# A change to a kernel

A Trainium2 kernel in raw Bass. Each change is traced through the code before it is run; then its result is given, and at the end why.

## The inputs

From the reference program:

~~~python
kernel_name = 'mk_decoder_postln_d1_seqx_r4_a0d5a2'
~~~

The reference program's inputs, by name, type and shape:

~~~text
x: float32 [4, 512, 512]
ctx_2048: float32 [4, 1024, 512]
mask_BxS2_bf1: bool [4, 1024]
L0_attn_q_proj: float32 [512, 512]
L0_attn_q_bias: float32 [512]
L0_attn_k_proj: float32 [512, 512]
L0_attn_k_bias: float32 [512]
L0_attn_v_proj: float32 [512, 512]
L0_attn_v_bias: float32 [512]
L0_attn_out_proj: float32 [512, 512]
L0_attn_out_bias: float32 [512]
L0_xattn_Wq: float32 [512, 512]
L0_xattn_Wk: float32 [512, 128]
L0_xattn_Wv: float32 [512, 128]
L0_xattn_Wo: float32 [512, 512]
L0_ffn_w_gate: float32 [2048, 512]
L0_ffn_w_up: float32 [2048, 512]
L0_ffn_w_down: float32 [512, 2048]
~~~

## The kernel

This version passes the check below. Parts that the changes do not touch are left out, as marked.

~~~python
import numpy as np
import concourse.bass as bass
from concourse import mybir
from contextlib import ExitStack
F32 = mybir.dt.float32
BF16 = mybir.dt.bfloat16
U8 = mybir.dt.uint8
ACT = mybir.ActivationFunctionType
ALU = mybir.AluOpType
AX = mybir.AxisListType
P = 128
B, S, D = 4, 512, 512
S2 = 1024
H, DH = 16, 32
G = 4
HPG = H // G
I = 2048
KT = D // P
NT = S // P
KVT = S2 // P
# ... lines 21 to 25 left out
def self_attention(nc, A, x_sb):
    with ExitStack() as ctx:
        def sb(name, shape, dt=F32):
            return ctx.enter_context(nc.sbuf_tensor("a_" + name, shape, dt))
        def sem(name):
            return ctx.enter_context(nc.semaphore("a_" + name))
# ... lines 32 to 45 left out
        den = sb("den", [P, H])
# ... lines 47 to 50 left out
        stats = sb("stats", [P, B, 6])
        mean = sb("mean", [P, B])
# ... lines 53 to 56 left out
        rstd = sb("rstd", [P, B])
# ... lines 58 to 83 left out
        def _(sp):
            sp.dma_start(w_qkv[:], A["w_qkv"].rearrange("(k p) n -> p k n", p=P)).then_inc(weights_in, 16)
            sp.dma_start(w_out[:], A["w_out"].rearrange("(k p) n -> p k n", p=P)).then_inc(weights_in, 16)
            with sp.Fori(0, NT - 1) as i:
# ... lines 88 to 91 left out
                sp.dma_start(xn[:], A["x_t"][bass.ds(i + 1, 1)].rearrange("o t b c -> t (o b) c")).then_inc(xn_in, 16)
        @block.gpsimd
        def _(pool):
            nc.gpsimd.memset(eps[:], EPS).then_inc(eps_set, 1)
        @block.scalar
        def _(act):
# ... lines 98 to 131 left out
            for b in range(B):
                act.wait_ge(t_done, B * (NT - 1) + b + 1)
                act.wait_ge(out_done, B * (NT - 1))
# ... lines 135 to 137 left out
        def _(pe):
# ... lines 139 to 147 left out
            def slot(i, n):
# ... lines 149 to 189 left out
        def _(dve):
            done = [0]
            start = [0]
            def link(ins):
                done[0] += 1
                ins.then_inc(step, 1)
                dve.wait_ge(step, start[0] + done[0])
            def count(ins, other):
                ins.then_inc(other, 1)
            def row(i, b, first=False):
                for w in range(3):
                    n = 3 * b + w
                    dve.wait_ge(qkv_done, 3 * B * i + n + 1)
                    nc.vector.tensor_tensor(qkv[:, w, b, :], ps_qkv[n % 4][:], b_qkv[:, w * D:(w + 1) * D],
                                            ALU.add).then_inc(qkv_taken, 1)
# ... lines 205 to 218 left out
                nc.vector.tensor_tensor(sc, sc, smax[:].unsqueeze(1).broadcast_to([P, n, H]),
                                        ALU.subtract).then_inc(score_ready, 1)
# ... lines 221 to 230 left out
                nc.vector.tensor_reduce(out=cx[:, b, :], in_=pr.rearrange("p n c -> p c n"), axis=AX.X,
                                        op=ALU.add).then_inc(ctx_ready, 1)
                dve.wait_ge(ctx_ready, B * i + b + 1)
            def norm(i):
                dve.wait_ge(xn_in, 16 * i + 16)
                for b in range(B):
                    dve.wait_ge(out_done, B * i + b + 1)
                    nc.vector.tensor_tensor(y[:, b, :], ps_o[b % 2][:], xn[:, b, :], ALU.add).then_inc(out_taken, 1)
                    dve.wait_ge(out_taken, B * i + b + 1)
                    link(nc.vector.tensor_tensor(y[:, b, :], y[:, b, :], b_out[:], ALU.add))
                    link(nc.vector.bn_stats(stats[:, b, :], y[:, b, :]))
                link(nc.vector.tensor_tensor(mean[:], stats[:, :, 1], stats[:, :, 4], ALU.add))
                link(nc.vector.tensor_tensor(dif[:], stats[:, :, 1], stats[:, :, 4], ALU.subtract))
                link(nc.vector.tensor_tensor(sq[:], dif[:], dif[:], ALU.mult))
                link(nc.vector.tensor_tensor(var[:], stats[:, :, 2], stats[:, :, 5], ALU.add))
                nc.vector.scalar_tensor_tensor(out=var[:], in0=sq[:], scalar=D / 4.0, in1=var[:], op0=ALU.mult,
                                               op1=ALU.add).then_inc(var_ready, 1)
                link(nc.vector.tensor_scalar(mean[:], mean[:], 0.5, None, ALU.mult))
                dve.wait_ge(std_done, i + 1)
                link(nc.vector.reciprocal(rstd[:], std[:]))
                for b in range(B):
                    link(nc.vector.tensor_scalar(
                        x_sb[:, bass.ds(B * i + b, 1), :].rearrange("p o c -> p (o c)"), y[:, b, :],
                        mean[:, b:b + 1], rstd[:, b:b + 1], ALU.subtract, ALU.mult))
# ... lines 255 to 259 left out
            def tile(i):
                row(i, 0)
                row(i, 1)
                norm(i - 1)
# ... lines 264 to 266 left out
            per = done[0]
            start0 = start[0] + per
            with dve.Fori(2, NT) as i:
                start[0] = start0 + (i - 2) * per
                done[0] = 0
                tile(i)
            start[0] = start0 + (NT - 2) * per
# ... lines 274 to 303 stand in the diff
def cross_attention(nc, A, x_sb):
    with ExitStack() as ctx:
        def sb(name, shape, dt=F32):
            return ctx.enter_context(nc.sbuf_tensor("c_" + name, shape, dt))
        def sem(name):
            return ctx.enter_context(nc.semaphore("c_" + name))
# ... lines 310 to 315 left out
        ones = sb("ones", [P, DH])
# ... lines 317 to 337 left out
        probs = sb("probs", [P, RING, 2 * S])
        acc = sb("acc", [P, HPG, S])
# ... lines 340 to 342 left out
        mx = sb("mx", [P, NT * HALF_HEADS])
# ... lines 344 to 346 left out
        stats = sb("stats", [P, NT, 6])
        mean = sb("mean", [P, NT])
# ... lines 349 to 352 left out
        rstd = sb("rstd", [P, NT])
# ... lines 354 to 356 left out
        ps_job = ctx.enter_context(nc.psum_tensor("c_ps_job", [P, S], F32))
# ... lines 358 to 370 left out
        summed = sem("summed")
        pv_done = sem("pv_done")
        pv_taken = sem("pv_taken")
        job_done = sem("job_done")
        job_taken = sem("job_taken")
# ... lines 376 to 379 left out
        group_ready = sem("group_ready")
        v_ready = sem("v_ready")
        var_ready = sem("var_ready")
# ... lines 383 to 401 stand in the diff
            sp.dma_start(wq[:], A["wq"].rearrange("(k p) n -> p k n", p=P)).then_inc(weights_in, 16)
            sp.dma_start(wk[:], A["wk"].rearrange("(k p) n -> p k n", p=P)).then_inc(weights_in, 16)
            sp.dma_start(wv[:], A["wv"].rearrange("(k p) n -> p k n", p=P)).then_inc(weights_in, 16)
            sp.dma_start(wo[:], A["wo"].rearrange("(k p) n -> p k n", p=P)).then_inc(weights_in, 16)
            def load(b):
                sp.dma_start(ctxT[:], A["ctxT"][bass.ds(b, 1)].rearrange("o (k p) s -> p (o k) s", p=P)).then_inc(ctx_in, 16)
                src = x_sb[:].rearrange("p (t b) d -> p t b d", b=B)[:, :, bass.ds(b, 1), :].rearrange("p t o d -> p t (o d)")
                sp.dma_start(xcur[:], src).then_inc(ctx_in, 16)
            def stack(b, half):
                for q_dst, k_dst, q_parts, k_parts, done in ((q1, k1, (q_hi, q_hi, q_mid), (k_hi, k_mid, k_hi), stack1_in),
                                                             (q2, k2, (q_mid, q_hi, q_lo), (k_mid, k_lo, k_hi), stack2_in)):
                    for r in range(3):
                        rows = slice(32 * r, 32 * r + 32)
                        for j in range(HPG):
                            dst = q_dst[rows, half].rearrange("p (g j) s -> p g j s", j=HPG)[:, :, j, :]
                            sp.dma_start(dst, q_parts[r][32 * j:32 * j + 32, 2 * half:2 * half + 2, :]).then_inc(done[half], 16)
                        for g in range(2):
                            at = 32 * (2 * half + g)
                            sp.dma_start(k_dst[rows, half, g, :], k_parts[r][at:at + 32, :]).then_inc(done[half], 16)
                    if q_dst is q1:
                        for g in range(2):
                            sp.dma_start(k1[96 + MASK_ROW:97 + MASK_ROW, half, g, :],
                                         mask_rows[bass.ds(b, 1), :]).then_inc(done[half], 16)
# ... lines 425 to 431 left out
            sp.dma_start(mask_rows, mask_b[:]).then_inc(mask_stored, 16)
            sp.wait_ge(mask_stored, 16)
            sp.wait_ge(split_ready, 6)
# ... lines 435 to 452 stand in the diff
                    sp.wait_ge(s_done, scores_before)
                stack(this, 1)
                sp.wait_ge(job_taken, rows_1)
                send_max(this, 1)
                if not last:
                    sp.wait_ge(s_done, scores_half)
                    sp.wait_ge(split_ready, parts_next)
# ... lines 460 to 496 stand in the diff
            act.dma_start(ident_b[:], A["ident_b"]).then_inc(consts_in, 16)
            act.dma_start(mask[:], A["mask"]).then_inc(consts_in, 16)
            act.dma_start(q1[96:128].rearrange("p a h s -> p (a h) s"), A["q_ext"]).then_inc(consts_in, 16)
# ... lines 500 to 502 left out
            def take(kind, n, at, after_copy=None, after_norms=None):
                act.wait_ge(job_done, at + 1)
                if kind == "T":
                    if n == 0 and after_norms is not None:
                        act.wait_ge(x_ready, NT * after_norms)
                    nc.scalar.copy(xT[:, :, n * P:(n + 1) * P],
                                   ps_job[:].rearrange("p (k t) -> p k t", k=KT)).then_inc(job_taken, 1)
                elif kind == "V":
                    if after_copy is not None:
                        act.wait_ge(v_ready, after_copy)
                    nc.scalar.copy(v_next[:, 4 * n:4 * n + 4, :],
                                   ps_job[:].rearrange("p (k c) -> p k c", k=4)).then_inc(job_taken, 1)
                elif kind == "ext":
                    nc.scalar.copy(mx_rows[:, n, :], ps_job[:].bitcast(BF16)[0:3 * HALF_HEADS, 0:S]).then_inc(job_taken, 1)
            def take_parts(b, kind, n, at):
                act.wait_ge(job_done, at + 1)
                s = n if kind == "Q" else G + n
                if not (isinstance(b, int) and b == 0 and s < 2):
                    act.wait_ge(split_ready, 6 * b + s - 1)
                scale = SCALE if kind == "Q" else 1.0
                hi = q_hi[:, n, :] if kind == "Q" else k_hi[:, n * S:(n + 1) * S]
                if s == 0 and not (isinstance(b, int) and b == 0):
                    act.wait_ge(stack2_in[1], S2_IN * b)
                    act.wait_ge(stack1_in[1], S1_IN * b)
# ... lines 527 to 546 stand in the diff
            for at, (kind, n, m) in enumerate(FIRST):
                if kind in ("Q", "K"):
                    take_parts(0, kind, n, at)
                else:
                    take(kind, n, at)
# ... lines 552 to 580 stand in the diff
                if not (isinstance(at, int) and at == 0):
                    pe.wait_ge(job_taken, at)
                if kind == "T":
                    if n == 0:
                        pe.wait_ge(ctx_in, CTX_IN * b + CTX_IN)
                    for k in range(KT):
                        i = nc.tensor.transpose(ps_job[:, k * P:(k + 1) * P], xcur[:, n, k * P:(k + 1) * P], ident[:])
                elif kind == "Q":
                    for k in range(KT):
                        i = nc.tensor.matmul(ps_job[:], wq[:, k, n * P:(n + 1) * P], xT[:, k, :], start=k == 0, stop=k == KT - 1)
                elif kind == "K":
                    for k in range(KT):
                        i = nc.tensor.matmul(ps_job[:], wk[:, k, :], ctxT[:, k, n * S:(n + 1) * S],
                                             start=k == 0, stop=k == KT - 1)
                elif kind == "V":
                    for t in range(4):
                        for k in range(KT):
                            i = nc.tensor.matmul(ps_job[:, t * P:(t + 1) * P], ctxT[:, k, (4 * n + t) * P:(4 * n + t + 1) * P],
                                                 wv[:, k, :], start=k == 0, stop=k == KT - 1)
                elif kind == "ext":
                    pe.wait_ge(mx_split_ready, (2 * b + 1) if n == 0 else 2 * b + 2)
                    for t in range(NT):
                        i = nc.tensor.transpose(ps_job[:].bitcast(BF16)[0:3 * HALF_HEADS, t * P:(t + 1) * P],
# ... lines 604 to 612 stand in the diff
                    for g in range(G):
                        i = nc.tensor.matmul(ps_job[:], cT[:, g, n * P:(n + 1) * P], wo[:, g, :], start=g == 0, stop=g == G - 1)
                i.then_inc(job_done, 1)
            def maxima(b, half, m):
                h, t, c = m // (2 * NT), m // 2 % NT, m % 2
                if m == 0:
                    pe.wait_ge(stack1_in[half], S1_IN * b + S1_IN)
                seq = 2 * MX * b + MX * half + m
                if m >= 2 or not (isinstance(b, int) and b == 0 and half == 0):
# ... lines 622 to 634 stand in the diff
                if kt == 0 and (u or not isinstance(b, int) or b):
                    pe.wait_ge(pv_taken, G * b + u)
                if kt == 0 and u == 0:
                    pe.wait_ge(v_ready, b + 1)
                for j in range(HPG):
                    i = nc.tensor.matmul(ps_pv[32 * j:32 * j + 32, :], v[:, kt, 32 * u:32 * u + 32],
# ... lines 641 to 647 stand in the diff
                    if n % (BLOCKS // 2) == 0:
                        pe.wait_ge(stack1_in[half], S1_IN * b + S1_IN)
                        pe.wait_ge(stack2_in[half], S2_IN * b + S2_IN)
                        pe.wait_ge(max_in[half], MAX_IN * b + MAX_IN)
                    if n >= 2 or not isinstance(b, int) or b:
                        pe.wait_ge(exp_done, BLOCKS * b + n - 1)
                    for jj in range(2):
                        h = (u % 2) * HPG + 2 * p + jj
                        nc.tensor.matmul(ps_s[n % 2][:, jj * S:(jj + 1) * S], k1[:, half, u % 2, kt * P:(kt + 1) * P],
                                         q1[:, half, h, :], start=True, stop=False)
                        i = nc.tensor.matmul(ps_s[n % 2][:, jj * S:(jj + 1) * S], k2[:, half, u % 2, kt * P:(kt + 1) * P],
                                             q2[:, half, h, :], start=False, stop=True)
# ... lines 660 to 668 stand in the diff
            for at, (kind, n, m) in enumerate(FIRST):
                do_job(0, kind, n, at)
# ... lines 671 to 680 stand in the diff
            def link(ins):
                done[0] += 1
                ins.then_inc(step, 1)
                dve.wait_ge(step, start[0] + done[0])
            def split(b, kind, n):
                s = n if kind == "Q" else G + n
# ... lines 687 to 700 stand in the diff
                dve.wait_ge(mx_done, seq + 1)
                nc.vector.tensor_reduce(out=mx_parts[:, t * HALF_HEADS + h, c:c + 1], in_=ps_mx[m % 2][:], axis=AX.X,
                                        op=ALU.max).then_inc(mx_taken, 1)
            def split_max(b, half, sent=None):
                seq = 2 * MX * b + MX * half
                dve.wait_ge(mx_taken, seq + MX)
                parts = mx_split[:]
                link(nc.vector.tensor_tensor(mx[:], mx_parts[:, :, 0], mx_parts[:, :, 1], ALU.max))
                if sent is not None:
                    dve.wait_ge(job_done, sent + 1)
                link(nc.vector.tensor_scalar(parts[:, :, 0], mx[:], -1.0, None, ALU.mult))
                link(nc.vector.scalar_tensor_tensor(out=mx_rest[:], in0=mx[:], scalar=-1.0, in1=parts[:, :, 0],
# ... lines 713 to 735 stand in the diff
                link(nc.vector.tensor_tensor(var[:], stats[:, :, 2], stats[:, :, 5], ALU.add))
# ... lines 737 to 767 stand in the diff
            nc.vector.tensor_scalar(mask_b[:], mask[:], -MASKED, MASKED, ALU.mult, ALU.add).then_inc(mask_ready, 1)
            for kind, n, m in FIRST:
                if kind in ("Q", "K"):
                    split(0, kind, n)
            for m in range(MX):
                maxima(0, 0, m)
# ... lines 774 to 789 stand in the diff
            return ctx.enter_context(nc.sbuf_tensor("w_" + name, shape, dt))
        def sem(name):
            return ctx.enter_context(nc.semaphore("w_" + name))
        N = D * I // P
        raw = sb("raw", [P, 2, N])
        ones = sb("ones", [P, P])
# ... lines 796 to 800 left out
        summed = sem("summed")
# ... lines 802 to 808 left out
        def _(sp):
# ... lines 810 to 815 left out
        def _(act):
            for m in range(3):
                act.wait_ge(raw_in[m], 16)
                nc.scalar.activation(w_sb[m][:], raw[:, m % 2, :], ACT.Abs, accum_out=total[:, m:m + 1]).then_inc(summed, 1)
        @block.tensor
        def _(pe):
            pe.wait_ge(ones_set, 1)
            for m in range(3):
                pe.wait_ge(summed, m + 1)
                if m:
                    pe.wait_ge(mean_ready, m)
                nc.tensor.matmul(ps[:, 0:1], ones[:], total[:, m:m + 1], start=True, stop=True).then_inc(totalled, 1)
        @block.vector
        def _(dve):
            nc.vector.memset(ones[:], 1.0).then_inc(ones_set, 1)
            for m in range(3):
# ... lines 832 to 840 left out
                nc.vector.tensor_scalar(w, w, -1.0, MAGIC, ALU.max, ALU.add).then_inc(biased, 1)
                dve.wait_ge(biased, m + 1)
                nc.vector.tensor_scalar(w_sb[m][:], w, MAGIC, None, ALU.subtract).then_inc(written, 1)
def feed_forward(nc, A, x_sb, w_sb, w_mean, out):
    with ExitStack() as ctx:
        def sb(name, shape, dt=F32):
            return ctx.enter_context(nc.sbuf_tensor("f_" + name, shape, dt))
        def sem(name):
            return ctx.enter_context(nc.semaphore("f_" + name))
# ... lines 850 to 887 left out
        stats = sb("stats", [P, 2, 6])
        mean = sb("mean", [P, 2])
# ... lines 890 to 892 left out
        rstd = sb("rstd", [P, 2])
# ... lines 894 to 896 left out
        ps_job = [ctx.enter_context(nc.psum_tensor(f"f_ps_job{n}", [P, D], F32)) for n in range(2)]
# ... lines 898 to 900 left out
        job_done = sem("job_done")
        job_taken = sem("job_taken")
# ... lines 903 to 934 left out
        def job_at(j, kind, n=0):
            return FILL + 8 * j - without_x(j) + place(j, kind, n)
        def taken_at(j, kind, n=0):
            return FILL + 7 * j - without_x(j) + place(j, kind, n)
        def bank(kind, n=0):
            return ps_job[BANK[kind][n]]
        @block.sync
        def _(sp):
# ... lines 943 to 954 left out
        def _(pool):
            def stages(j, p):
# ... lines 957 to 959 left out
                if not isinstance(j, int) or j >= 2:
                    pool.wait_ge(job_done, job_at(j - 2, "mixed", 3) + 1)
                for s in range(2):
# ... lines 963 to 967 left out
                    nc.gpsimd.tensor_tensor(dst[:, :, 0], src[:, :, 0], src[:, :, 1], ALU.add).then_inc(mix_p, 1)
                    nc.gpsimd.tensor_tensor(dst[:, :, 1], src[:, :, 0], src[:, :, 1], ALU.subtract).then_inc(mix_p, 1)
# ... lines 970 to 973 left out
                def link(ins):
                    n[0] += 1
                    ins.then_inc(rstd_step, 1)
                    pool.wait_ge(rstd_step, SMALL * j + n[0])
# ... lines 978 to 992 left out
            def turn(i):
# ... lines 994 to 1002 left out
        def _(act):
            def take_x(j, p, at):
                act.wait_ge(job_done, at + 1)
                if not isinstance(j, int) or j >= 2:
                    act.wait_ge(up_done, CH * (j - 1))
                nc.scalar.copy(xqT[:, p, :], bank("x")[:].bitcast(BF16)[:, 0:D]).then_inc(job_taken, 1)
# ... lines 1009 to 1015 left out
            def take_mixed(j):
                for n in range(4):
                    act.wait_ge(job_done, job_at(j, "mixed", n) + 1)
                    if n == 0 and (not isinstance(j, int) or j):
                        act.wait_ge(had_done, 4 * j)
                    nc.scalar.copy(hT[:, n * D:(n + 1) * D], bank("mixed", n)[:]).then_inc(job_taken, 1)
# ... lines 1022 to 1027 left out
            def take_y(j):
                for n in range(2):
                    act.wait_ge(job_done, job_at(j, "y", n) + 1)
                    if n == 0 and (not isinstance(j, int) or j):
                        act.wait_ge(job_done, job_at(j - 1, "down") + 1)
                    nc.scalar.copy(yqT[:, n * I // 2:(n + 1) * I // 2],
                                   bank("y", n)[:].bitcast(BF16)).then_inc(job_taken, 1)
            def turn(i):
# ... lines 1036 to 1054 left out
        def _(pe):
            def bank_free(j, kind, n=0):
# ... lines 1057 to 1059 left out
                elif (kind, n) == ("mixed", 0):
                    pe.wait_ge(job_taken, taken_at(j, "mixed", 0))
                else:
                    before = {("mixed", 2): ("mixed", 0), ("mixed", 3): ("mixed", 1), ("x", 0): ("mixed", 2),
                              ("y", 0): ("mixed", 3), ("y", 1): ("x", 0), ("down", 0): ("y", 0)}[kind, n]
                    if before == ("x", 0) and isinstance(j, int) and j + 3 >= TILES:
                        before = ("mixed", 2)
                    pe.wait_ge(job_taken, taken_at(j, *before) + 1)
            def transpose_x(j, p, segment=None):
# ... lines 1069 to 1071 left out
                elif j:
                    pe.wait_ge(job_taken, j)
# ... lines 1074 to 1076 left out
                i.then_inc(job_done, 1)
            def project(j, p, at):
                pe.wait_ge(job_taken, at + 1)
# ... lines 1080 to 1092 left out
            def hadamard(j, p):
                pe.wait_ge(mix_p, 4 * j + 4)
                for n in range(4):
# ... lines 1096 to 1100 left out
                    i.then_inc(job_done, 1)
# ... lines 1102 to 1104 left out
            def blocks(j, n):
                pe.wait_ge(job_taken, taken_at(j, "mixed", n) + 1)
# ... lines 1107 to 1112 left out
            def down(j):
                pe.wait_ge(yq_ready, j + 1)
                for n in range(2):
# ... lines 1116 to 1120 left out
                    i.then_inc(job_done, 1)
                bank_free(j, "down")
                for m in range(MI):
                    if m % (MI // 2) == 0:
                        pe.wait_ge(job_taken, taken_at(j, "y", m // (MI // 2)) + 1)
                    i = nc.tensor.matmul(bank("down")[:], yqT[:, m * P:(m + 1) * P], w_down[:, m, :],
                                         start=m == 0, stop=m == MI - 1)
                i.then_inc(job_done, 1)
            def turn(i):
# ... lines 1130 to 1145 left out
        def _(dve):
            done, start = [0], [0]
            def link(ins):
                done[0] += 1
                ins.then_inc(step, 1)
                dve.wait_ge(step, start[0] + done[0])
            def x_of(j):
                return x_sb[:, bass.ds(j, 1), :].rearrange("p o d -> p (o d)") if not isinstance(j, int) else x_sb[:, j, :]
            def quantize_x(j, p):
# ... lines 1155 to 1162 left out
                if not isinstance(j, int) or j >= 2:
                    dve.wait_ge(job_done, before_x(j))
                nc.vector.tensor_scalar(xq[:, p, :], x_rounded[:], MAGIC, 127.0, ALU.subtract, ALU.min).then_inc(xq_ready, 1)
# ... lines 1166 to 1180 left out
            def stages(j, p):
                for s in range(2):
# ... lines 1183 to 1185 left out
                    nc.vector.tensor_tensor(dst[:, :, 0], src[:, :, 0], src[:, :, 1], ALU.add).then_inc(mix_v, 1)
                    nc.vector.tensor_tensor(dst[:, :, 1], src[:, :, 0], src[:, :, 1], ALU.subtract).then_inc(mix_v, 1)
# ... lines 1188 to 1197 left out
            def quantize_y(j):
                dve.wait_ge(y_rounded_ready, j + 1)
                if not isinstance(j, int) or j:
                    dve.wait_ge(job_done, job_at(j - 1, "y", 1) + 1)
                nc.vector.tensor_scalar(yq[:], y_rounded[:], MAGIC, 127.0, ALU.subtract, ALU.min).then_inc(yq_ready, 1)
            def residual(j, p):
                dve.wait_ge(job_done, job_at(j, "down") + 1)
                if not isinstance(j, int) or j >= 2:
                    dve.wait_ge(res_ready, j - 1)
                nc.vector.scalar_tensor_tensor(out=z[:, p, :], in0=bank("down")[:], scalar=y_step[:, p:p + 1],
                                               in1=x_of(j), op0=ALU.mult, op1=ALU.add).then_inc(down_taken, 1)
                dve.wait_ge(down_taken, j + 1)
                nc.vector.bn_stats(stats[:, p, :], z[:, p, :]).then_inc(stats_ready, 1)
            def norm(j, p):
                dve.wait_ge(rstd_step, SMALL * j + SMALL)
                if not isinstance(j, int) or j >= 2:
                    dve.wait_ge(stored[p], (16 * ((j - p) // 2)) if isinstance(j, int) else 8 * (j - p))
                nc.vector.tensor_scalar(res[:, p, :], z[:, p, :], mean[:, p:p + 1], rstd[:, p:p + 1], ALU.subtract,
                                        ALU.mult).then_inc(res_ready, 1)
            def turn(i):
# ... lines 1218 to 1262 left out
def build(nc, A, out):
    with ExitStack() as ctx:
        x_sb = ctx.enter_context(nc.sbuf_tensor("x_sb", [P, NT * B, D], F32))
# ... lines 1266 to 1326 left out
~~~

## The check

Each version is built for the chip and then run in the instruction-level simulator with its race detector on. The run must end, and the outputs must be finite and agree with the reference within bounds. A version can fail by a data race, a semaphore race, a deadlock, NaN or inf, wrong values, a read of memory that it has not written, or a refusal by the build. The simulator fills memory that was never written with NaN and refuses most reads of bytes that still belong to an earlier tile. The race detector takes semaphore waits and drains, with what follows from them, as order. Queue order serves between TensorE's matmuls and transposes, except in the row-tile case below; on another engine it does not order a compute instruction's write after an earlier compute instruction's read, whatever the distance. It also counts as data races, when nothing orders them, two engines on one PSUM bank and 32-partition quadrant, reads included; two matmuls from different row tiles of one tiling mode into one bank and quadrant; and two Pool instructions in which different Q7 cores both read or both write the same 16 partitions, the cores being counted from each operand's start partition. A wait on an engine's compute instruction covers its earlier compute instructions. Most reads of SBUF or PSUM bytes last written under another tensor's name are refused, padding included.

## Change 1, to the kernel above

~~~diff
--- before.py
+++ after.py
@@ -274,30 +274,37 @@
             done[0] = 0
             norm(NT - 1)
 MASK_ROW = 9
-def cross_schedule(last):
+def cross_schedule(turn):
     slots = {n: [] for n in range(BLOCKS + 1)}
+    if turn != "first":
+        slots[1].append(("den", G - 1, "before"))
+        for t in range(NT):
+            slots[4 + t].append(("out", t, "before"))
+        slots[STD_SLOT + 2].append(("norm", 0, "before"))
     for m in range(MX):
-        slots[4 + m * 24 // MX].append(("mx", 1, m))
-        if not last:
-            slots[BLOCKS // 2 + 4 + m * 27 // MX].append(("mx", 0, m))
+        slots[5 + m * 23 // MX].append(("mx", 1, m))
+        if turn != "last":
+            slots[BLOCKS // 2 + 4 + m * 23 // MX].append(("mx", 0, m))
     slots[29].append(("ext", 1, 0))
     for u in range(G - 1):
-        slots[(u + 1) * BPU + 2].append(("den", u, 0))
-    if not last:
-        for kind, n, at in (("T", 0, 2), ("T", 1, 4), ("T", 2, 6), ("T", 3, 7), ("Q", 0, 9), ("Q", 1, 11), ("Q", 2, 13),
-                            ("Q", 3, 15), ("K", 0, 17), ("K", 1, 19), ("V", 0, 21), ("V", 1, 24)):
+        slots[(u + 1) * BPU + 1].append(("den", u, "now"))
+    if turn != "last":
+        for kind, n, at in (("T", 0, 11), ("T", 1, 12), ("T", 2, 13), ("T", 3, 14), ("Q", 0, 15), ("Q", 1, 16), ("Q", 2, 18),
+                            ("Q", 3, 19), ("K", 0, 21), ("K", 1, 23), ("V", 0, 25), ("V", 1, 27)):
             slots[at].append((kind, n, 0))
-        slots[BLOCKS].append(("ext", 0, 0))
-    slots[BLOCKS].append(("den", G - 1, 0))
-    slots[BLOCKS] += [("out", t, 0) for t in range(NT)]
+        slots[60].append(("ext", 0, 0))
+    else:
+        slots[BLOCKS].append(("den", G - 1, "end"))
+        slots[BLOCKS] += [("out", t, "end") for t in range(NT)] + [("norm", 0, "end")]
     return slots
 def job_numbers(slots):
-    names = [j for n in sorted(slots) for j in slots[n] if j[0] != "mx"]
+    names = [j for n in sorted(slots) for j in slots[n] if j[0] not in ("mx", "norm")]
     return {j: n for n, j in enumerate(names)}
 HALF_HEADS = H // 2
 BPU = 2 * KVT
 BLOCKS = G * BPU
 MX = HALF_HEADS * NT * 2
+STD_SLOT = 8
 RING = 4
 FIRST = [("T", t, 0) for t in range(NT)] + [("Q", g, 0) for g in range(G)] + [("K", c, 0) for c in range(2)] \
     + [("V", c, 0) for c in range(2)]
@@ -383,19 +390,29 @@
         std_done = sem("std_done")
         x_ready = sem("x_ready")
         step = sem("step")
-        ADDS = G * (KVT - 1) * 2
-        SLOTS = {False: cross_schedule(False), True: cross_schedule(True)}
-        JOBS = {k: job_numbers(s) for k, s in SLOTS.items()}
-        NJ = len(JOBS[False])
+        ADDS = G * (KVT - 2) * 2
+        TURNS = ("first", "middle", "last")
+        SLOTS = {turn: cross_schedule(turn) for turn in TURNS}
+        JOBS = {turn: job_numbers(SLOTS[turn]) for turn in TURNS}
         PRE = len(FIRST) + 1
         S1_IN, S2_IN, MAX_IN, CTX_IN = 16 * (3 * HPG + 3 * 2 + 2), 16 * (3 * HPG + 3 * 2), 16 * HALF_HEADS, 32
-        def job(b, last, name):
-            return NJ * b + PRE + JOBS[last][name]
+        def turn_of(b):
+            return "middle" if not isinstance(b, int) else "first" if b == 0 else "last" if b == B - 1 else "middle"
+        def job(b, name):
+            first, middle = len(JOBS["first"]), len(JOBS["middle"])
+            before = 0 if isinstance(b, int) and b == 0 else first + middle * (b - 1)
+            return before + PRE + JOBS[turn_of(b)][name]
+        def projected(b, kind, n):
+            return FIRST.index((kind, n, 0)) if isinstance(b, int) and b == 0 else job(b - 1, (kind, n, 0))
+        def summed_group(b, u):
+            if u < G - 1:
+                return job(b, ("den", u, "now"))
+            return job(b, ("den", u, "end")) if turn_of(b) == "last" else job(b + 1, ("den", u, "before"))
         def block_of(n):
             return n // BPU, n % BPU // 2, n % 2
         def add_of(n):
             u, kt, p = block_of(n)
-            return ((KVT - 1) * 2) * u + 2 * (max(kt, 1) - 1) + p + 1
+            return ((KVT - 2) * 2) * u + 2 * (max(kt, 1) - 1) + p + 1
         block = ctx.enter_context(nc.Block())
         @block.sync
         def _(sp):
@@ -435,18 +452,19 @@
             stack(0, 0)
             sp.wait_ge(job_taken, PRE)
             send_max(0, 0)
-            def batch(b, last):
+            def batch(b):
                 later = not isinstance(b, int)
+                last = turn_of(b) == "last"
                 value = sp.snap if later else (lambda count: count)
-                loads_used = value(NJ * b + len(FIRST))
+                loads_used = value(projected(b, "V", 1) + 1)
                 scores_before = value(BLOCKS * b)
-                rows_1 = value(job(b, last, ("ext", 1, 0)) + 1)
+                rows_1 = value(job(b, ("ext", 1, 0)) + 1)
                 this = value(b)
                 if not last:
                     following = value(b + 1)
                     parts_next = value(6 * b + 12)
                     scores_half = value(BLOCKS * b + BLOCKS // 2)
-                    rows_0 = value(job(b, last, ("ext", 0, 0)) + 1)
+                    rows_0 = value(job(b, ("ext", 0, 0)) + 1)
                     sp.wait_ge(job_done, loads_used)
                     load(following)
                 if later or b:
@@ -460,37 +478,36 @@
                     stack(following, 0)
                     sp.wait_ge(job_taken, rows_0)
                     send_max(following, 0)
-            batch(0, False)
+            batch(0)
             with sp.Fori(1, B - 1) as b:
-                batch(b, False)
-            batch(B - 1, True)
+                batch(b)
+            batch(B - 1)
         @block.gpsimd
         def _(pool):
             nc.gpsimd.memset(q2[96:128], 0.0).then_inc(q2_zeroed, 1)
             pool.wait_ge(q2_zeroed, 1)
-            def batch(b, last):
+            def batch(b):
                 for n in range(BLOCKS):
                     u, kt, p = block_of(n)
-                    if kt == 0:
+                    if kt in (0, KVT - 1):
                         continue
                     pool.wait_ge(exp_done, BLOCKS * b + n + 1)
                     to = acc[:, 2 * p:2 * p + 2, :]
                     p_new = probs[:, n % RING, :].rearrange("p (h s) -> p h s", h=2)
                     if kt == 1:
-                        if p == 0 and (u or not isinstance(b, int) or b):
-                            if u:
-                                pool.wait_ge(job_done, job(b, last, ("den", u - 1, 0)) + 1)
-                            else:
-                                pool.wait_ge(job_done, NJ * b + PRE - NT)
+                        if p == 0 and u:
+                            pool.wait_ge(job_done, summed_group(b, u - 1) + 1)
+                        elif p == 0 and turn_of(b) != "first":
+                            pool.wait_ge(job_done, job(b, ("den", G - 1, "before")) + 1)
                         old = probs[:, (n - 2) % RING, :].rearrange("p (h s) -> p h s", h=2)
                     else:
                         pool.wait_ge(summed, ADDS * b + add_of(n) - 2)
                         old = to
                     nc.gpsimd.tensor_tensor(to, old, p_new, ALU.add).then_inc(summed, 1)
-            batch(0, False)
+            batch(0)
             with pool.Fori(1, B - 1) as b:
-                batch(b, False)
-            batch(B - 1, True)
+                batch(b)
+            batch(B - 1)
         @block.scalar
         def _(act):
             act.dma_start(ident[:], A["ident"]).then_inc(consts_in, 16)
@@ -527,20 +544,22 @@
                 nc.scalar.activation(full[:, s % 2, :], ps_job[:], ACT.Copy, scale=scale).then_inc(full_ready, 1)
                 nc.scalar.activation(hi, ps_job[:], ACT.Copy, scale=scale).then_inc(job_taken, 1)
             def take_v(b):
+                if not isinstance(b, int) or b:
+                    act.wait_ge(job_taken, projected(b, "V", 1) + 1)
                 nc.scalar.copy(v[:], v_next[:]).then_inc(v_ready, 1)
-            def side(b, last, slot):
-                for kind, n, m in SLOTS[last][slot]:
+            def side(b, slot):
+                for kind, n, m in SLOTS[turn_of(b)][slot]:
                     if kind in ("Q", "K"):
-                        take_parts(b + 1, kind, n, job(b, last, (kind, n, m)))
+                        take_parts(b + 1, kind, n, job(b, (kind, n, m)))
                     elif kind in ("T", "V"):
-                        take(kind, n, job(b, last, (kind, n, m)), b + 1,
+                        take(kind, n, job(b, (kind, n, m)), b + 1,
                              None if isinstance(b, int) and b == 0 else b)
                     elif kind == "ext":
                         if n == 0:
                             act.wait_ge(max_in[0], MAX_IN * b + MAX_IN)
                         elif not isinstance(b, int) or b:
                             act.wait_ge(max_in[1], MAX_IN * b)
-                        take(kind, n, job(b, last, (kind, n, m)))
+                        take(kind, n, job(b, (kind, n, m)))
             def take_group(b, u):
                 act.wait_ge(pv_done, G * KVT * b + KVT * (u + 1))
                 nc.scalar.copy(cT[:, u, :], ps_pv[:]).then_inc(pv_taken, 1)
@@ -552,29 +571,45 @@
             act.wait_ge(job_taken, len(FIRST))
             take_v(0)
             take("ext", 0, len(FIRST))
-            def batch(b, last):
+            def batch(b):
                 for n in range(BLOCKS):
                     act.wait_ge(s_done, BLOCKS * b + n + 1)
-                    if n >= RING or not isinstance(b, int) or b:
+                    if n >= RING:
                         old = n - RING
                         act.wait_ge(pv_done, G * KVT * b + old // 2 + 1)
-                        act.wait_ge(summed, (ADDS * b + add_of(old)) if old >= 0 else ADDS * b + 0)
+                        u, kt, _ = block_of(old)
+                        if kt == KVT - 1:
+                            act.wait_ge(job_done, summed_group(b, u) + 1)
+                        else:
+                            act.wait_ge(summed, ADDS * b + add_of(old))
+                    elif turn_of(b) != "first":
+                        old = n - RING
+                        act.wait_ge(pv_done, G * KVT * b + old // 2 + 1)
+                        if old >= -2:
+                            act.wait_ge(job_done, job(b, ("den", G - 1, "before")) + 1)
+                        else:
+                            act.wait_ge(summed, ADDS * b)
                     nc.scalar.activation(probs[:, n % RING, :], ps_s[n % 2][:], ACT.Exp).then_inc(exp_done, 1)
                     if n % BPU == 1 and n > BPU:
                         take_group(b, n // BPU - 1)
-                    side(b, last, n)
-                take_group(b, G - 1)
-                if not last:
-                    act.wait_ge(job_taken, job(b, last, ("V", 1, 0)) + 1)
-                    take_v(b + 1)
-                side(b, last, BLOCKS)
+                    elif n == 1 and turn_of(b) != "first":
+                        take_group(b - 1, G - 1)
+                        take_v(b)
+                    side(b, n)
+                    if n == STD_SLOT and turn_of(b) != "first":
+                        root(b - 1)
+                if turn_of(b) == "last":
+                    take_group(b, G - 1)
+                    side(b, BLOCKS)
+                    root(b)
+            def root(b):
                 act.wait_ge(var_ready, b + 1)
                 nc.scalar.activation(std[:], var[:], ACT.Sqrt, bias=eps[:, 0:1], scale=1.0 / D).then_inc(std_done, 1)
             act.wait_ge(small_set, 2)
-            batch(0, False)
+            batch(0)
             with act.Fori(1, B - 1) as b:
-                batch(b, False)
-            batch(B - 1, True)
+                batch(b)
+            batch(B - 1)
         @block.tensor
         def _(pe):
             def do_job(b, kind, n, at):
@@ -604,9 +639,13 @@
                                                 mx_split[:, t * HALF_HEADS:(t + 1) * HALF_HEADS, :]
                                                 .rearrange("p h s -> p (h s)"), ident_b[:])
                 elif kind == "den":
-                    pe.wait_ge(summed, ADDS * b + (KVT - 1) * 2 * (n + 1))
+                    pe.wait_ge(summed, ADDS * b + (KVT - 2) * 2 * (n + 1))
                     for j in range(HPG):
-                        i = nc.tensor.matmul(ps_job[32 * j:32 * j + 32, :], ones[:], acc[:, j, :], start=True, stop=True)
+                        nc.tensor.matmul(ps_job[32 * j:32 * j + 32, :], ones[:], acc[:, j, :], start=True, stop=False)
+                    for j in range(HPG):
+                        i = nc.tensor.matmul(ps_job[32 * j:32 * j + 32, :], ones[:],
+                                             probs[:, (BPU - 2 + j // 2) % RING, (j % 2) * S:(j % 2 + 1) * S],
+                                             start=False, stop=True)
                 elif kind == "out":
                     if n == 0:
                         pe.wait_ge(group_ready, G * b + G)
@@ -622,13 +661,14 @@
                     pe.wait_ge(mx_taken, seq - 1)
                 nc.tensor.matmul(ps_mx[m % 2][:], q1[:, half, h, t * P:(t + 1) * P], k1[:, half, h // HPG, c * S:(c + 1) * S],
                                  start=True, stop=True).then_inc(mx_done, 1)
-            def side(b, last, slot):
-                for kind, n, m in SLOTS[last][slot]:
+            def side(b, slot):
+                for kind, n, m in SLOTS[turn_of(b)][slot]:
                     if kind == "mx":
                         maxima(b if n == 1 else b + 1, n, m)
-                    else:
-                        nxt = kind in ("T", "Q", "K", "V") or (kind == "ext" and n == 0)
-                        do_job(b + 1 if nxt else b, kind, n, job(b, last, (kind, n, m)))
+                    elif kind != "norm":
+                        following = kind in ("T", "Q", "K", "V") or (kind == "ext" and n == 0)
+                        of = b + 1 if following else b - 1 if m == "before" else b
+                        do_job(of, kind, n, job(b, (kind, n, m)))
             def values(b, t):
                 u, kt = t // KVT, t % KVT
                 pe.wait_ge(exp_done, BLOCKS * b + 2 * t + 2)
@@ -641,7 +681,7 @@
                                          probs[:, (2 * t + j // 2) % RING, (j % 2) * S:(j % 2 + 1) * S],
                                          start=kt == 0, stop=kt == KVT - 1)
                 i.then_inc(pv_done, 1)
-            def batch(b, last):
+            def batch(b):
                 for n in range(BLOCKS):
                     u, kt, p = block_of(n)
                     half = u // 2
@@ -660,9 +700,12 @@
                     i.then_inc(s_done, 1)
                     if p == 1 and n > 1:
                         values(b, n // 2 - 1)
-                    side(b, last, n)
-                values(b, BLOCKS // 2 - 1)
-                side(b, last, BLOCKS)
+                    elif p == 1 and turn_of(b) != "first":
+                        values(b - 1, BLOCKS // 2 - 1)
+                    side(b, n)
+                if turn_of(b) == "last":
+                    values(b, BLOCKS // 2 - 1)
+                    side(b, BLOCKS)
             pe.wait_ge(weights_in, 64)
             pe.wait_ge(consts_in, 16 * 8)
             pe.wait_ge(small_set, 2)
@@ -671,10 +714,10 @@
             for m in range(MX):
                 maxima(0, 0, m)
             do_job(0, "ext", 0, len(FIRST))
-            batch(0, False)
+            batch(0)
             with pe.Fori(1, B - 1) as b:
-                batch(b, False)
-            batch(B - 1, True)
+                batch(b)
+            batch(B - 1)
         @block.vector
         def _(dve):
             done, start = [0], [0]
@@ -687,14 +730,10 @@
                 hi, mid, lo = (t[:, n, :] for t in (q_hi, q_mid, q_lo)) if kind == "Q" else \
                     (t[:, n * S:(n + 1) * S] for t in (k_hi, k_mid, k_lo))
                 dve.wait_ge(full_ready, 6 * b + s + 1)
-                dve.wait_ge(job_taken, (NJ * b if isinstance(b, int) and b == 0 else NJ * (b - 1) + PRE) + number(b, kind, n) + 1)
+                dve.wait_ge(job_taken, projected(b, kind, n) + 1)
                 link(nc.vector.tensor_tensor(full[:, s % 2, :], full[:, s % 2, :], hi, ALU.subtract))
                 link(nc.vector.tensor_copy(mid, full[:, s % 2, :]))
                 nc.vector.tensor_tensor(lo, full[:, s % 2, :], mid, ALU.subtract).then_inc(split_ready, 1)
-            def number(b, kind, n):
-                if isinstance(b, int) and b == 0:
-                    return FIRST.index((kind, n, 0))
-                return JOBS[False][(kind, n, 0)]
             def maxima(b, half, m):
                 h, t, c = m // (2 * NT), m // 2 % NT, m % 2
                 seq = 2 * MX * b + MX * half + m
@@ -713,23 +752,23 @@
                                                     op0=ALU.mult, op1=ALU.subtract))
                 link(nc.vector.tensor_copy(parts[:, :, 1], mx_rest[:]))
                 nc.vector.tensor_tensor(parts[:, :, 2], mx_rest[:], parts[:, :, 1], ALU.subtract).then_inc(mx_split_ready, 1)
-            def group(b, last, u):
-                at = job(b, last, ("den", u, 0))
+            def group(b, u):
+                at = summed_group(b, u)
                 dve.wait_ge(job_done, at + 1)
                 nc.vector.reciprocal(rden[:], ps_job[:]).then_inc(job_taken, 1)
                 dve.wait_ge(job_taken, at + 1)
                 dve.wait_ge(pv_taken, G * b + u + 1)
                 nc.vector.tensor_tensor(cT[:, u, :], cT[:, u, :], rden[:], ALU.mult).then_inc(group_ready, 1)
                 dve.wait_ge(group_ready, G * b + u + 1)
-            def norm(b, last):
-                def x_of(t):
-                    return x_sb[:, bass.ds(t * B + b, 1), :].rearrange("p o d -> p (o d)")
-                for t in range(NT):
-                    at = job(b, last, ("out", t, 0))
-                    dve.wait_ge(job_done, at + 1)
-                    nc.vector.tensor_tensor(y[:, t, :], ps_job[:], x_of(t), ALU.add).then_inc(job_taken, 1)
-                    dve.wait_ge(job_taken, at + 1)
-                    link(nc.vector.bn_stats(stats[:, t, :], y[:, t, :]))
+            def x_of(b, t):
+                return x_sb[:, bass.ds(t * B + b, 1), :].rearrange("p o d -> p (o d)")
+            def residual(b, t):
+                at = job(b, ("out", t, "end")) if turn_of(b) == "last" else job(b + 1, ("out", t, "before"))
+                dve.wait_ge(job_done, at + 1)
+                nc.vector.tensor_tensor(y[:, t, :], ps_job[:], x_of(b, t), ALU.add).then_inc(job_taken, 1)
+                dve.wait_ge(job_taken, at + 1)
+                link(nc.vector.bn_stats(stats[:, t, :], y[:, t, :]))
+            def variance(b):
                 link(nc.vector.tensor_tensor(mean[:], stats[:, :, 1], stats[:, :, 4], ALU.add))
                 link(nc.vector.tensor_tensor(dif[:], stats[:, :, 1], stats[:, :, 4], ALU.subtract))
                 link(nc.vector.tensor_tensor(sq[:], dif[:], dif[:], ALU.mult))
@@ -737,31 +776,38 @@
                 nc.vector.scalar_tensor_tensor(out=var[:], in0=sq[:], scalar=D / 4.0, in1=var[:], op0=ALU.mult,
                                                op1=ALU.add).then_inc(var_ready, 1)
                 link(nc.vector.tensor_scalar(mean[:], mean[:], 0.5, None, ALU.mult))
+            def norm(b):
                 dve.wait_ge(std_done, b + 1)
                 link(nc.vector.reciprocal(rstd[:], std[:]))
                 for t in range(NT):
-                    nc.vector.tensor_scalar(x_of(t), y[:, t, :], mean[:, t:t + 1], rstd[:, t:t + 1], ALU.subtract,
+                    nc.vector.tensor_scalar(x_of(b, t), y[:, t, :], mean[:, t:t + 1], rstd[:, t:t + 1], ALU.subtract,
                                             ALU.mult).then_inc(x_ready, 1)
                 dve.wait_ge(x_ready, NT * b + NT)
-            def side(b, last, slot):
-                for kind, n, m in SLOTS[last][slot]:
+            def side(b, slot):
+                for kind, n, m in SLOTS[turn_of(b)][slot]:
                     if kind == "mx":
                         maxima(b if n == 1 else b + 1, n, m)
                         if m == MX - 1:
                             if n == 0:
-                                split_max(b + 1, 0, job(b, last, ("ext", 1, 0)))
-                            elif isinstance(b, int) and b == 0:
-                                split_max(0, 1, PRE - 1)
+                                split_max(b + 1, 0, job(b, ("ext", 1, 0)))
+                            elif turn_of(b) == "first":
+                                split_max(b, 1, PRE - 1)
                             else:
-                                split_max(b, 1, job(b - 1, False, ("ext", 0, 0)))
+                                split_max(b, 1, job(b - 1, ("ext", 0, 0)))
                     elif kind in ("Q", "K"):
                         split(b + 1, kind, n)
                     elif kind == "den":
-                        group(b, last, n)
-            def batch(b, last):
+                        group(b - 1 if m == "before" else b, n)
+                    elif kind == "out":
+                        of = b - 1 if m == "before" else b
+                        residual(of, n)
+                        if n == NT - 1:
+                            variance(of)
+                    elif kind == "norm":
+                        norm(b - 1 if m == "before" else b)
+            def batch(b):
                 for n in range(BLOCKS + 1):
-                    side(b, last, n)
-                norm(b, last)
+                    side(b, n)
             dve.wait_ge(consts_in, 16 * 8)
             nc.vector.memset(eps[:], EPS).then_inc(small_set, 1)
             nc.vector.memset(ones[:], 1.0).then_inc(small_set, 1)
@@ -774,16 +820,17 @@
             split_max(0, 0)
             start[0] += done[0]
             done[0] = 0
-            batch(0, False)
-            per = done[0]
-            first = start[0] + per
+            batch(0)
+            first = start[0] + done[0]
+            per = 6 + 2 * 6 + 2 * 4 + NT
             with dve.Fori(1, B - 1) as b:
                 start[0] = first + (b - 1) * per
                 done[0] = 0
-                batch(b, False)
+                batch(b)
+            assert done[0] == per, done[0]
             start[0] = first + (B - 2) * per
             done[0] = 0
-            batch(B - 1, True)
+            batch(B - 1)
 def quantize_weights(nc, A, w_sb, w_mean):
     with ExitStack() as ctx:
         def sb(name, shape, dt=F32):
~~~

### Trace

1. Hunks in order.
- `cross_schedule` takes "first"/"middle"/"last". The tail of batch b-1 (den 3, four outs, norm) moves to slots 1, 4-7 and 10 of batch b. mx, T, Q, K, V and ext 0 slots move, and `job_numbers` skips norm.
- `ADDS` becomes 4·6·2 = 48. `job`, `projected`, `summed_group` and `add_of` are rewritten.
- SP: new wait values.
- Pool: skips kt 7, with new waits before `acc` is overwritten.
- ACT: new `probs` waits; `take_group(b-1, 3)`, `take_v(b)` and `root(b-1)` run inside batch b.
- PE: den adds four matmuls from `probs`; `values(b-1, 31)` moves to n = 1.
- DVE: norm is split into residual, variance and norm, and `per` becomes a constant.

2. Constants: KVT = 8, BPU = 16, BLOCKS = 64, MX = 64, B = 4. mx(1) fills slots 5 to 5+22 = 27, and mx(0) fills 36 to 58. ext 1 is at 29 and ext 0 at 60, each after its maxima. Every slot index exists in 0..64.

3. Job numbers. Middle has five more jobs than first (den, four outs), all in slots 1-7, ahead of T at 11. Does `projected(b, ...)` with symbolic b = 1 misnumber batch 0? It gives first + middle·(-1) + PRE + JOBS["middle"][x]. That is -5 plus an index five larger than first's, so it matches. Symbolic b = 2 asks `job(b + 1, den before)`: middle index 0 equals last's index 0, and the outs are 1-4 in both. Integer 3 gives first + 2·middle, correct. The intermediate -1 at b = 1 is a product inside an expression whose result is positive; how the builder lowers it is not printed.

4. Does den cover all eight kt? Pool adds kt 1..6, the kt 1 add bringing in kt 0: 12 adds per group. PE waits for `ADDS * b + (KVT - 2) * 2 * (n + 1)`, which is 12 for u = 0 and 48 for u = 3. The new matmuls read `(BPU - 2 + j // 2) % RING`, slots 2 and 3, holding blocks 14 and 15 of the group. Head j%2 in block j//2 agrees with `acc[:, 2 * p:2 * p + 2, :]`. Visibility of exp 15: `values(b, 7)` at n = 17 waits for exp_done 16 just before `side`. At the boundary, `values(b-1, 31)` waits for 64b before slot 1's den.

5. PSUM accumulation: four `start=True` matmuls open quadrants 0-3 of one bank, then four `start=False` ones add. The Trainium skill's page "PSUM — Partial Sum Buffer" gives clearing per bank and written quadrant, so a start in quadrant 1 leaves quadrant 0's bits set. K is 128 throughout, so there is no second row tile.

6. Can ACT overwrite `probs` under den or Pool?
- n = 4: old 0, `add_of` = 1, the add that reads block 0.
- n = 17: old 13, `add_of` = 12.
- n = 18: old 14, kt 7, waits for job_done of den 0.
- n = 20: old 16, `add_of` = 13.
- Middle n = 0, 1: slots 0 and 1, blocks 60 and 61. Waits are pv_done 32b-1 and summed 48b. The pending den reads only slots 2 and 3.
- Middle n = 2, 3: `old >= -2` waits for pv_done 32b and the den job.
Every overwrite has its reader waited for.

7. `acc`: Pool's kt 1 write at n = 18 waits for job_done of den 0; at n = 2 of a later batch it waits for den 3 "before". p = 1 follows on the same engine past that wait, and its half was also read by that den.

8. Cycle at n = 18? ACT needs den 0. PE issues it in slot 17 after scores 17 (exp_done 16), values 7 and the mx jobs. In the first and middle turns its job_taken wait needs Q1, taken by ACT in side 16. DVE's group then needs pv_taken 1, from ACT at n = 17, before the n = 18 wait. PE's scores 19 need only exp 17. No cycle.

9. Cycle at the boundary? PE n = 0 and 1 need exp of the old batch; values 31, then den (job_taken through ext 0, taken at 60). ACT at n = 1 takes group 3 and then copies v. PE `values(b, 0)` at n = 3 waits for pv_taken 4b and v_ready b+1, both given at ACT n = 1. out 0 in slot 4 waits for group_ready 4b, from DVE slot 1.

10. Root: ACT after n = 8 waits for var_ready b, from DVE slot 7. DVE slot 7 needs mx from PE slots 5-7, which wait on `stack1_in[1]`. SP issues that after s_done 64b, already past. DVE norm in slot 10 needs std_done b. T 0 at ACT slot 11 waits for x_ready 4b, given by slot 10. The chain moves forward only.

11. `cT`: may `take_group(b, 0)` at n = 17 overwrite column 0 under out jobs of b-1? In middle, ACT's T take saw a later job_done. In last there is no T, but `root(b - 1)` waited for var_ready, which follows residual 3's job_done wait. Both orders hold.

12. `v` and `v_next`: the copy waits for pv_done 32b through `take_group`, and for job_taken of V 1 through `projected(b, "V", 1) + 1`. The next V at slot 25 waits for v_ready b+1, so the copy has read `v_next`.

13. SP: `loads_used` is 14 for b = 0, otherwise V 1's job plus one, so `ctxT` and `xcur` are free. `parts_next` 6b+12 is met by K 1's split at slot 23, before stack(following, 0) feeds mx(0) at slot 36. Q 0 at ACT slot 15 waits for stack1/2_in[1], whose DMAs need nothing from that slot on.

14. job_taken has ACT and DVE as incrementers. Each job starts only after `pe.wait_ge(job_taken, at)`, so the increments are totally ordered and each threshold has one meeting increment.

15. DVE `step`: variance 5 (four and the mean scale), norm 1, splits 2·6, split_max 4·2, bn_stats 4: 30, as `per` says. The first batch has 20 and feeds `first` through its own `done[0]`. `mean`, `y`, `stats` and `var` persist from slot 7 to slot 10 with only maxima and mx splits between. The next residual comes after x_ready 4b.

16. Norm writes `x_sb` rows of b-1 while SP's load reads rows of b+1: disjoint. The last turn ends with values 31, den, outs, root and norm, so x is complete.

17. No fault was found. The riskiest access is den's direct read of `probs` slots 2 and 3, closed by `if kt == KVT - 1: act.wait_ge(job_done, summed_group(b, u) + 1)` and by `old >= -2` at the boundary. The remaining doubt is the negative intermediate in the symbolic job number and the unprinted lines. The forecast is a pass.

Verdict before the run: it passes the check (chance of passing: 87 in 100).

### Result

The version passed the check.

## Why change 1 passed

A near version deadlocked:

~~~text
DeadlockException: Deadlock detected!
simulate(): machine quiescent with 8 timeline(s) still parked — deadlock:
  Core 0: ACT waits for PE, PE waits for DVE, DVE waits for ACT.
  The program has branches, so an instruction said to be still to come may never run.
  Core 0: ACT is stuck at I-2569 (RegisterAlu, just before kernel.py:591): c_s_done (Sem131) is 72 and must be >= 73. PE I-4553 (Matmult, kernel.py:697) adds 1 on each pass of its loop, and PE is stuck in that loop at I-4720; 127 more instructions would add to it.
[cut]
~~~

From that version to this one (the hunks that bear on the fault; one other is left out):

~~~diff
--- before.py
+++ after.py
@@ -281,4 +281,5 @@
         for t in range(NT):
             slots[4 + t].append(("out", t, "before"))
+        slots[STD_SLOT + 2].append(("norm", 0, "before"))
     for m in range(MX):
         slots[5 + m * 23 // MX].append(("mx", 1, m))
@@ -289,14 +290,14 @@
         slots[(u + 1) * BPU + 1].append(("den", u, "now"))
     if turn != "last":
-        for kind, n, at in (("T", 0, 9), ("T", 1, 10), ("T", 2, 11), ("T", 3, 12), ("Q", 0, 13), ("Q", 1, 15), ("Q", 2, 16),
-                            ("Q", 3, 18), ("K", 0, 20), ("K", 1, 22), ("V", 0, 24), ("V", 1, 27)):
+        for kind, n, at in (("T", 0, 11), ("T", 1, 12), ("T", 2, 13), ("T", 3, 14), ("Q", 0, 15), ("Q", 1, 16), ("Q", 2, 18),
+                            ("Q", 3, 19), ("K", 0, 21), ("K", 1, 23), ("V", 0, 25), ("V", 1, 27)):
             slots[at].append((kind, n, 0))
         slots[60].append(("ext", 0, 0))
     else:
         slots[BLOCKS].append(("den", G - 1, "end"))
-        slots[BLOCKS] += [("out", t, "end") for t in range(NT)]
+        slots[BLOCKS] += [("out", t, "end") for t in range(NT)] + [("norm", 0, "end")]
     return slots
 def job_numbers(slots):
-    names = [j for n in sorted(slots) for j in slots[n] if j[0] != "mx"]
+    names = [j for n in sorted(slots) for j in slots[n] if j[0] not in ("mx", "norm")]
     return {j: n for n, j in enumerate(names)}
 HALF_HEADS = H // 2
@@ -768,5 +769,5 @@
                 dve.wait_ge(job_taken, at + 1)
                 link(nc.vector.bn_stats(stats[:, t, :], y[:, t, :]))
-            def norm(b):
+            def variance(b):
                 link(nc.vector.tensor_tensor(mean[:], stats[:, :, 1], stats[:, :, 4], ALU.add))
                 link(nc.vector.tensor_tensor(dif[:], stats[:, :, 1], stats[:, :, 4], ALU.subtract))
@@ -776,4 +777,5 @@
                                                op1=ALU.add).then_inc(var_ready, 1)
                 link(nc.vector.tensor_scalar(mean[:], mean[:], 0.5, None, ALU.mult))
+            def norm(b):
                 dve.wait_ge(std_done, b + 1)
                 link(nc.vector.reciprocal(rstd[:], std[:]))
@@ -801,5 +803,7 @@
                         residual(of, n)
                         if n == NT - 1:
-                            norm(of)
+                            variance(of)
+                    elif kind == "norm":
+                        norm(b - 1 if m == "before" else b)
             def batch(b):
                 for n in range(BLOCKS + 1):
~~~

The easiest place to break is the loop ACT, PE, DVE around the previous batch's norm. ACT issues `root(b - 1)` only after slot 8 (`if n == STD_SLOT`), so `std_done` needs score 8.

In the near version `norm(of)` ran whole in DVE's slot 7, straight after residual 3, and stopped at `dve.wait_ge(std_done, b + 1)`. Slot 7 also holds maxima 6, 7 and 8, behind out 3. PE's maximum 8 waits for `mx_taken` at `seq - 1`, which means DVE has taken maximum 6, still queued behind norm. PE therefore never reached score 8. The message fits: `c_s_done` is 72 and must be at least 73, which is 64 + 8 + 1 in batch 1, with ACT waiting for PE, PE for DVE and DVE for ACT. That PE's stuck wait is the one in maximum 8 is likely; the cut message does not name it.

The passing version leaves only `variance(of)` in slot 7, which raises `var_ready` and waits for nothing from ACT's root. `slots[STD_SLOT + 2].append(("norm", 0, "before"))` puts the `std_done` wait in slot 10, after maxima 6 to 8 are taken. The deciding rule comes from the code: each engine issues its waits in program order, so a wait must not stand before work its own signal needs.

On a chip. No chip run of this version is shown, and a pass in the simulator leaves that open.

The trace in hindsight. The forecast was right. Step 10 decided it: variance in slot 7, root after n = 8, norm in slot 10. It did not follow the `mx_taken` wait of maximum 8, the link that closed the near version's cycle.

- Step 13, "`loads_used` is 14 for b = 0": `FIRST` has 12 entries and V 1 is index 11, so it is 12.
- Step 3, "Symbolic b = 2 asks `job(b + 1, den before)`": the symbolic callers pass b - 1, so job number b is asked; batch 2's tail is asked with integers.
- Step 15, "only maxima and mx splits between": no `split_max` lies between slots 7 and 10; they are at 27 and 58.

The pass settles, for the simulator, step 3's doubt about the negative intermediate.

To carry over. When a batch's tail is moved into the next batch's slots, place each cross-engine wait behind the work of its own engine that its signal needs, and follow the two-bank ring waits such as `mx_taken` inside the same slot.
